# A change to a kernel

A Trainium2 kernel in raw Bass. Each change is traced through the code before it is run; then its result is given, and at the end why.

## The inputs

From the reference program:

~~~python
kernel_name = 'mk_prb_d1_jaxref_r8_ecc7ff'
_drawn_inputs = setup_inputs
def setup_inputs(seed: int=0):
    np.random.seed(seed)
    _w = jnp.asarray
    def _L0_attn_setup():
        import jax, jax.numpy as jnp
        import numpy as np
        D_MODEL = 256
        N_HEADS = 16
        N_KV = 4
        GROUP = N_HEADS // N_KV
        D_K = D_MODEL // N_HEADS
        D_V = D_MODEL // N_KV
        THETA = 10000.0
        Q_DIM = N_HEADS * D_K
        K_DIM = N_KV * D_K
        V_DIM = N_KV * D_V
        def _apply_rope(t, sin, cos):
            half = t.shape[-1] // 2
            x1, x2 = (t[..., :half], t[..., half:])
            rot = jnp.concatenate([-x2, x1], axis=-1)
            return t * cos + rot * sin
        key = jax.random.key(seed)
        k1, k2, k3 = jax.random.split(key, 3)
        x = jax.random.normal(k1, (2, 256, D_MODEL), dtype=jnp.float32)
        W_attn = jax.random.normal(k2, (D_MODEL, Q_DIM + K_DIM + V_DIM), dtype=jnp.float32) * 0.02
        W_out = jax.random.normal(k3, (N_HEADS * D_V, D_MODEL), dtype=jnp.float32) * 0.02
        b_out = jnp.zeros((D_MODEL,), dtype=jnp.float32)
        return {'x': x, 'W_attn': W_attn, 'W_out': W_out, 'b_out': b_out}
    _L0_attn_in = _L0_attn_setup()
    def _L0_ffn_setup():
        import jax, jax.numpy as jnp
        import numpy as np
        H, I, E, K = (256, 512, 8, 2)
        B, S = (1, 256)
        def _silu_mul(gu):
            d = gu.shape[-1] // 2
            return jax.nn.silu(gu[..., :d]) * gu[..., d:]
        key = jax.random.key(seed)
        ks = jax.random.split(key, 6)
        w_scale = 0.02
        return {'x': jax.random.normal(ks[0], (B, S, H), jnp.float32), 'gate_w': jax.random.normal(ks[1], (H, E), jnp.float32) * w_scale, 'base_gate_up': jax.random.normal(ks[2], (H, 2 * I), jnp.float32) * w_scale, 'base_down': jax.random.normal(ks[3], (I, H), jnp.float32) * w_scale, 'expert_gate_up': jax.random.normal(ks[4], (E, H, 2 * I), jnp.float32) * w_scale, 'expert_down': jax.random.normal(ks[5], (E, I, H), jnp.float32) * w_scale}
    _L0_ffn_in = _L0_ffn_setup()
    _d = {'L0_attn_x': _L0_attn_in['x'], 'L0_attn_W_attn': _L0_attn_in['W_attn'], 'L0_attn_W_out': _L0_attn_in['W_out'], 'L0_attn_b_out': _L0_attn_in['b_out'], 'L0_ffn_gate_w': _L0_ffn_in['gate_w'], 'L0_ffn_base_gate_up': _L0_ffn_in['base_gate_up'], 'L0_ffn_base_down': _L0_ffn_in['base_down'], 'L0_ffn_expert_gate_up': _L0_ffn_in['expert_gate_up'], 'L0_ffn_expert_down': _L0_ffn_in['expert_down']}
    _x0 = _d['L0_attn_x']
    _d['L0_attn_x'] = jax.random.normal(jax.random.fold_in(jax.random.key(seed), 1), (2, 1024, 256), dtype=_x0.dtype)
    del _x0
    return _d
def setup_inputs(seed=0):
    import zlib
    import numpy as np
    out = dict(_drawn_inputs(seed))
    spreads = {'L0_attn_b_out': (0.0, 0.789)}
    factors = {'L0_attn_W_attn': 8.0,
     'L0_attn_W_out': 8.0,
     'L0_ffn_gate_w': 3.873,
     'L0_ffn_expert_gate_up': 3.336,
     'L0_ffn_expert_down': 3.34,
     'L0_ffn_base_gate_up': 8.0,
     'L0_ffn_base_down': 8.0}
    for name, (base, spread) in spreads.items():
        noise = np.random.default_rng([zlib.crc32(name.encode()), seed]).standard_normal(out[name].shape)
        drawn = base * np.exp(spread * noise) if base else spread * noise
        out[name] = jnp.asarray(drawn.astype(out[name].dtype))
    for name, factor in factors.items():
        out[name] = (out[name] * factor).astype(out[name].dtype)
    return out
~~~

## The kernel

This version passes the check below. Parts that the changes do not touch are left out, as marked.

~~~python
from contextlib import ExitStack
import concourse.bass as bass
import concourse.mybir as mybir
P = 128
B, L, D = 2, 1024, 256
NH, NKV, DK, DV = 16, 4, 16, 64
E, I = 8, 512
TOK = B * L
NT = TOK // P
TB = L // P
KC = D // P
IC = I // P
NHK = NH + NKV
QK_COLS = NHK * DK
VG_COLS = NKV * DV + E
# ... lines 16 to 22 stand in the diff
GROUPS = B * NKV
QH = 512
QT = QH // P
UNITS = GROUPS * 2 * (L // QH)
EPS = 1e-5
SCALE = DK ** -0.5
C_ID, C_TRI, C_COS, C_SIN = 0, 128, 256, 384
# ... lines 30 to 33 left out
def build(nc, x, w_attn, w_out, b_out, gate_w, base_gu, base_dn, exp_gu, exp_dn, consts, out):
    F32, F32R, I32 = mybir.dt.float32, mybir.dt.float32r, mybir.dt.int32
    ALU, ACT, AX = mybir.AluOpType, mybir.ActivationFunctionType, mybir.AxisListType
    ds = bass.ds
    ctx = ExitStack()
# ... lines 39 to 44 stand in the diff
        yd = nc.dram_tensor("yd", (ROWS, D), F32, kind="Internal").ap()
        qd = nc.dram_tensor("qd", ((GROUPS + 1) * 2 * L, P), F32, kind="Internal").ap()
        kd = nc.dram_tensor("kd", ((GROUPS // 2 + 1) * L, 2 * ST), F32, kind="Internal").ap()
        vd = nc.dram_tensor("vd", ((GROUPS // 2 + 1) * L, 2 * DV), F32, kind="Internal").ap()
        cd = nc.dram_tensor("cd", ((UNITS + 1) * P, QH), F32, kind="Internal").ap()
        cst = sb("cst", [P, C_ALL])
        zero = sb("zero", [P, D])
        ones = sb("ones", [P, P])
        bias = sb("bias", [P, D])
        ident = cst[:, C_ID:C_ID + P]
        tri = cst[:, C_TRI:C_TRI + P]
# ... lines 56 to 66 stand in the diff
        ctx_nrm = big[:, 13312:14336].rearrange("p (r q) -> p r q", r=2)
        den = big[:, 14336:14848]
        rden = big[:, 14848:15360]
        y_pick = big[:, 15360:15360 + NT * 2 * D].rearrange("p (t s d) -> p t s d", t=NT, s=2)
        ct = big[:, 23552:27648].rearrange("p (r c q) -> p r c q", r=4, c=8)
        mid = sb("mid", [P, 4608])
        xs = mid[:, 0:NT * D].rearrange("p (t d) -> p t d", d=D)
# ... lines 74 to 84 stand in the diff
        rope_b = wrk[:, 3712:4352].rearrange("p (r h c) -> p r h c", r=2, h=NHK)
        roped = wrk[:, 4352:4992].rearrange("p (r h c) -> p r h c", r=2, h=NHK)
# ... lines 87 to 93 stand in the diff
        fy = wrk[:, 2560:2560 + 2 * D].rearrange("p (r d) -> p r d", r=2)
        fa = wrk[:, 3072:3072 + 2 * D].rearrange("p (r d) -> p r d", r=2)
        fb = wrk[:, 3584:3584 + 2 * D].rearrange("p (r d) -> p r d", r=2)
        xt_in = sb("xt_in", [P, 2, D])
        xT = sb("xT", [P, 2, D])
# ... lines 99 to 106 left out
        r_eq = sb("r_eq", [P, NT * E * E])
# ... lines 108 to 111 left out
        wts = sb("wts", [P, 4, NT])
        cum = sb("cum", [P, 2, 8 + NT, E])
        cumt = sb("cumt", [P, 2, 4 + E])
        ntl = sb("ntl", [P, E])
        slotf = sb("slotf", [P, NT, E])
# ... lines 117 to 128 stand in the diff
        s_bn, s_mv, s_veps, s_std, s_rstd = sem("bn_done"), sem("mv_done"), sem("veps_done"), sem("std_done"), sem("rstd_done")
        a_xn = sem("a_xn_ready")
        a_xl = sem("a_xn_tile")
        a_xtp, a_xt = sem("a_xT_in_psum"), sem("a_xT_ready")
        a_qk, a_vg = sem("a_qk_in_psum"), sem("a_vg_in_psum")
        a_vev = sem("a_v_evacuated")
        a_ra, a_rb = sem("a_rope_cos"), sem("a_rope_sin")
        a_ro, a_hi, a_lo = sem("a_roped"), sem("a_high_part"), sem("a_low_part")
        a_qst = [sem(f"a_qkv_stored{i}") for i in range(2)]
        r_ch, r_sel, r_cnt, r_d, r_e, r_pos = sem("r_chain"), sem("r_selected"), sem("r_counted"), sem("r_diff"), sem("r_exp"), sem("r_pos_ready")
        s_disp = sem("rows_dispatched")
        f_xl = [sem(f"f_x_loaded{i}") for i in range(2)]
        f_xtp, f_xt = sem("f_xT_in_psum"), sem("f_xT_ready")
        f_g, f_u, f_th, f_s, f_h = sem("f_gate_in_psum"), sem("f_up_in_psum"), sem("f_tanh"), sem("f_gate_silu"), sem("f_hidden")
        f_htp, f_ht, f_y, f_ye = sem("f_hT_in_psum"), sem("f_hT_ready"), sem("f_y_in_psum"), sem("f_y_evacuated")
        f_ys = [sem(f"f_y_stored{i}") for i in range(2)]
        t_q = [sem(f"t_q_loaded{i}") for i in range(4)]
        t_k, t_v = sem("t_k_loaded"), [sem(f"t_v_loaded{i}") for i in range(2)]
# ... lines 147 to 179 left out
        FILL_AGO = [3, 2, 4, 3, 3, 2, 4, 3]
        def misc_of(lu, slot):
            return [n for l, n in BODY if l == lu and SLOT[n] == slot]
# ... lines 183 to 195 stand in the diff
            sp.dma_start(cst[:, :], consts).then_inc(s_cst, 16)
            xv = x.rearrange("b (t p) d -> p (b t) d", p=P)
            for j in range(4):
                sp.dma_start(xs[:, 4 * j:4 * j + 4, :], xv[:, 4 * j:4 * j + 4, :]).then_inc(s_x[j], 16)
            sp.dma_start(w_in[:, :, 0:QK_COLS + NKV * DV], w_attn.rearrange("(k p) n -> p k n", p=P)).then_inc(s_win, 16)
            sp.dma_start(w_in[:, :, QK_COLS + NKV * DV:], gate_w.rearrange("(k p) n -> p k n", p=P)).then_inc(s_win, 16)
            sp.dma_start(bias[:, :], b_out.partition_broadcast(P)).then_inc(s_bias, 16)
            for b in range(B):
# ... lines 204 to 206 left out
                with sp.Fori(0, TB // 2) as i:
                    for h in range(2):
# ... lines 209 to 211 left out
                        sp.dma_start(vb[ds(row, P), :, :], v_out[:, h, :].rearrange("p (c d) -> p c d", c=NKV // 2)).then_inc(a_qst[h], 16)
# ... lines 213 to 278 left out
            for t in range(NT):
                b, tb = divmod(t, TB)
                half, q0 = divmod(tb, QT)
# ... lines 282 to 291 left out
                sp.dma_start(ct[:, t % 4, :, :], src[half, :, :, q0 * P:(q0 + 1) * P]).then_inc(o_ct[t % 4], 16)
# ... lines 293 to 297 left out
        def _(pool):
            nc.gpsimd.memset(zero[:, :], 0.0).then_inc(s_mem, 1)
            nc.gpsimd.memset(ones[:, :], 1.0).then_inc(s_mem, 1)
            nc.gpsimd.memset(stack[:, :, :, MCOL:], 0.0).then_inc(s_mem, 1)
            pool.wait_ge(s_mem, 3)
# ... lines 303 to 309 stand in the diff
                nc.gpsimd.tensor_scalar(xt_in[:, t, :], xs[:, t, :], 1.0, 0.0, ALU.mult, ALU.add).then_inc(a_xl, 1)
            for b in range(B):
                with pool.Fori(0, TB // 2 - b) as i:
                    for h in range(2):
# ... lines 314 to 316 left out
                        nc.gpsimd.tensor_tensor(xt_in[:, h:h + 1, :], xs[:, ds(t + 2, 1), :], zero[:, :].unsqueeze(1), ALU.add).then_inc(a_xl, 1)
                        pool.wait_ge(a_hi, 2 * t + 2)
                        nc.gpsimd.tensor_tensor(stack[:, h, 0:NH, 2 * DK:3 * DK].bitcast(F32R), roped[:, h, 0:NH, :],
                                                stack[:, h, 0:NH, 0:DK], ALU.subtract).then_inc(a_lo, 1)
                        nc.gpsimd.tensor_tensor(stack[:, h, NH:, DK:2 * DK].bitcast(F32R), roped[:, h, NH:, :],
                                                stack[:, h, NH:, 0:DK], ALU.subtract).then_inc(a_lo, 1)
            for t in (NT - 2, NT - 1):
                h = t % 2
                pool.wait_ge(a_hi, 2 * t + 2)
                nc.gpsimd.tensor_tensor(stack[:, h, 0:NH, 2 * DK:3 * DK].bitcast(F32R), roped[:, h, 0:NH, :],
                                        stack[:, h, 0:NH, 0:DK], ALU.subtract).then_inc(a_lo, 1)
                nc.gpsimd.tensor_tensor(stack[:, h, NH:, DK:2 * DK].bitcast(F32R), roped[:, h, NH:, :],
                                        stack[:, h, NH:, 0:DK], ALU.subtract).then_inc(a_lo, 1)
# ... lines 330 to 341 stand in the diff
            nc.gpsimd.memset(k_nat[:, :, 2 * ST:], 0.0).then_inc(t_kpad, 1)
            nc.gpsimd.memset(v_nat[:, 1, :, :], 0.0).then_inc(t_set, 1)
            pool.wait_ge(f_y, NF)
            nc.gpsimd.memset(acc[:, 1, :, :, :], 1.0).then_inc(t_set, 1)
            pool.sem_inc(t_add, 6)
            with pool.Fori(0, UNITS // 8) as it:
                for lu in range(8):
                    u2 = lu % 2
                    for a, (first, kt) in enumerate([(0, 1), (2, 3), (None, 4), (None, 5), (None, 6), (None, 7)]):
                        pool.wait_ge(t_e, at(it, lu, 8, kt + 3))
                        o = acc[:, u2, a % 2, :, :]
                        if first is None:
                            pool.wait_ge(t_add, at(it, lu, 6, 6 + a - 1))
                            nc.gpsimd.tensor_tensor(o, o, probs[:, kt, :, :], ALU.add).then_inc(t_add, 1)
                        else:
# ... lines 357 to 361 left out
                            nc.gpsimd.tensor_tensor(o, probs[:, first, :, :], probs[:, kt, :, :], ALU.add).then_inc(t_add, 1)
            for h in range(2):
                pool.wait_ge(f_ys[h], YS_ALL[h])
            for t in range(NT):
                for s in range(2):
                    pool.indirect_dma_start(y_pick[:, t, s, :], None, yd,
                                            bass.IndirectOffsetOnAxis(ap=pos[:, s, t:t + 1], axis=0)).then_inc(o_y[t % 4], 16)
                if t >= 3:
# ... lines 370 to 381 stand in the diff
                act.sem_inc(t_cst[h], 16)
                act.sem_inc(o_st[h], 16)
            act.sem_inc(t_e, 2)
            act.sem_inc(t_pv, 5)
            act.sem_inc(t_nrm, 2)
            def std_of(q):
                act.wait_ge(s_veps, q + 1)
# ... lines 389 to 397 stand in the diff
            def a_xT_out(t, h):
                act.wait_ge(a_xtp, t + 1)
                act.wait_ge(a_vg, t + 1)
                nc.scalar.activation(xT[:, h, :], bank[5 * h][:, 0:D], ACT.Copy).then_inc(a_xt, 1)
            def a_out(t, h, stored):
# ... lines 403 to 405 left out
                nc.scalar.activation(lg[:, ds(t, 1), :], bank[3 + h][:, NKV * DV:VG_COLS].unsqueeze(1), ACT.Copy).then_inc(a_vev, 1)
                act.wait_ge(a_ro, t + 3)
                nc.scalar.activation(stack[:, h, 0:NH, 0:2 * DK].rearrange("p h (c k) -> p h c k", c=2).bitcast(F32R),
                                     roped[:, h, 0:NH, :].unsqueeze(2).to_broadcast([P, NH, 2, DK]), ACT.Copy).then_inc(a_hi, 1)
                nc.scalar.activation(stack[:, h, NH:, 0:4 * DK].rearrange("p h (c k) -> p h c k", c=2)[:, :, :, 0:DK].bitcast(F32R),
                                     roped[:, h, NH:, :].unsqueeze(2).to_broadcast([P, NKV, 2, DK]), ACT.Copy).then_inc(a_hi, 1)
            a_xT_out(0, 0)
            for q in range(4):
                if q in (1, 2):
                    std_of(q + 1)
                with act.Fori(0, 2 - q // 3) as i:
                    for h in range(2):
# ... lines 418 to 423 stand in the diff
            act.dma_start(qd[GROUPS * 2 * L:, :].rearrange("(k p) d -> p k d", p=P),
                          zero[:, 0:P].unsqueeze(1).to_broadcast([P, 2 * L // P, P])).then_inc(s_zero, 16)
            act.dma_start(kd[GROUPS // 2 * L:, :].rearrange("(k p) d -> p k d", p=P),
                          zero[:, 0:2 * ST].unsqueeze(1).to_broadcast([P, L // P, 2 * ST])).then_inc(s_zero, 16)
            act.dma_start(vd[GROUPS // 2 * L:, :].rearrange("(k p) d -> p k d", p=P),
# ... lines 429 to 441 stand in the diff
            tanh(0, 0)
            ev_xT(1, 1)
            def act_step(n, h):
                tanh(n, h)
                ev_hT(n - 1, 1 - h)
                act.wait_ge(f_u, n)
                ev_xT(n + 1, 1 - h)
            for n in range(1, 5):
                act_step(n, n % 2)
                if n == 3:
                    act.wait_ge(r_d, 1)
                    nc.scalar.activation(wts[:, 1, :], wts[:, 0, :], ACT.Exp).then_inc(r_e, 1)
# ... lines 454 to 465 stand in the diff
            def ev_misc(it, lu, name):
                act.wait_ge(t_misc, misc_index(it, lu, name) + 1)
                if name == "T1":
                    dst = QT1[:, (lu + 3) % 2, :]
# ... lines 470 to 478 left out
                nc.scalar.activation(dst, ps_misc, ACT.Copy).then_inc(t_miscev, 1)
            ADDS = [1, 1, 2, 2, 3, 4, 5, 6]
            def act_gap(n, gap):
                item, _ = gaps.get((n, gap), ((0, 0), None))
                if isinstance(item[1], str):
# ... lines 484 to 497 stand in the diff
                    for m in range(4):
                        for name in misc_of(lu, 2 * m):
                            ev_misc(it, lu, name)
# ... lines 501 to 506 left out
                        if m == 0:
                            act.wait_ge(t_pv, at(it, lu, 8, 8))
                            act.wait_ge(t_nrm, at(it, lu, 1, 1))
                            nc.scalar.activation(ctx_raw[:, (lu + 1) % 2, :], ps_ctx, ACT.Copy).then_inc(t_cev, 1)
# ... lines 511 to 525 left out
        def _(dve):
            def layer_norm(q):
                tiles = range(4 * q, 4 * q + 4)
# ... lines 529 to 545 left out
            dve.wait_ge(s_cst, 16)
            for q in range(4):
                if q in (1, 2):
                    layer_norm(q + 1)
                with dve.Fori(0, 2) as i:
                    for h in range(2):
# ... lines 552 to 557 left out
                        sn = sinT[:, ds(tb, 1), :].to_broadcast([P, NHK, DK])
                        nc.vector.tensor_tensor(rope_a[:, h, :, :], qk, cs, ALU.mult).then_inc(a_ra, 1)
                        nc.vector.tensor_tensor(rope_b[:, h, :, 0:H2], qk[:, :, H2:], sn[:, :, 0:H2], ALU.mult).then_inc(a_rb, 1)
                        nc.vector.tensor_tensor(rope_b[:, h, :, H2:], qk[:, :, 0:H2], sn[:, :, H2:], ALU.mult).then_inc(a_rb, 1)
                        dve.wait_ge(a_ra, t + 1)
# ... lines 563 to 568 stand in the diff
            def gate_up(n, h):
# ... lines 570 to 578 stand in the diff
            steps = [0]
            def link(ins):
                steps[0] += 1
                ins.then_inc(r_ch, 1)
                dve.wait_ge(r_ch, steps[0])
            dve.wait_ge(a_vev, NT)
            dve.wait_ge(s_mem, 7)
# ... lines 586 to 589 left out
            c_end, x_end = 0, 1
# ... lines 591 to 621 left out
            def route_tiles():
# ... lines 623 to 629 left out
                for sh in (1, 2, 4):
                    link(V.tensor_tensor(cumt[:, 1 - s2, 4:], cumt[:, s2, 4:], cumt[:, s2, 4 - sh:4 + E - sh], ALU.add))
                    s2 = 1 - s2
            def route_experts():
                cm2 = r_eq[:, 0:XTILES * E].rearrange("p (k e) -> p k e", e=E)
# ... lines 635 to 641 stand in the diff
                link(V.tensor_tensor(slotf[:, :, :], cum[:, c_end, 8:, :], tmp[:, :, :], ALU.subtract))
                link(V.tensor_tensor(slotf[:, :, :], slotf[:, :, :], pre, ALU.add))
                link(V.tensor_tensor(slotf[:, :, :], slotf[:, :, :], ntl[:, :].unsqueeze(1).to_broadcast([P, NT, E]), ALU.add))
            def route_positions():
                for s in range(2):
                    link(V.tensor_tensor(tmp[:, :, :], sel[:, s, :, :], slotf[:, :, :], ALU.mult))
                    link(V.tensor_reduce(posf[:, s, :], tmp[:, :, :], AX.X, ALU.add))
# ... lines 649 to 656 stand in the diff
                part()
            n0 = len(between)
# ... lines 659 to 665 stand in the diff
                dve.wait_ge(t_p1, at(it, lu + 2, 16, j + 1))
                V.tensor_reduce(mpart[:, lu % 2, j:j + 1], ps_misc if it is None else bank[FILL_BANK[j % 8]], AX.X, ALU.max).then_inc(t_red, 1)
            def negmax(it, lu):
# ... lines 669 to 676 left out
            def normalise(it, lu):
                dve.wait_ge(t_rd, at(it, lu, 4, 4))
                dve.wait_ge(t_cev, at(it, lu, 1, 1))
                dve.wait_ge(t_cst[(lu + 1) % 2], 16 * (lu // 2) + 16 if it is None else it * 64 + (16 * (lu // 2) + 16))
                V.tensor_tensor(ctx_nrm[:, (lu + 1) % 2, :], ctx_raw[:, (lu + 1) % 2, :], rden, ALU.mult).then_inc(t_nrm, 1)
            def total(it, lu):
                dve.wait_ge(t_add, at(it, lu, 6, 6))
                a = acc[:, (lu - 1) % 2, :, :, :]
                V.tensor_tensor(a[:, 0, :, :], a[:, 0, :, :], a[:, 1, :, :], ALU.add).then_inc(t_sum, 1)
            def dve_gap(n, gap):
                item, _ = gaps.get((n, gap), ((0, ""), None))
                if not isinstance(item[1], str):
                    reduce(None, *item)
# ... lines 690 to 705 stand in the diff
            with dve.Fori(0, UNITS // 8) as it:
                for lu in range(8):
                    for m in range(4):
# ... lines 709 to 742 left out
        def _(pe):
            mm = nc.tensor.matmul
            tr = nc.tensor.transpose
            pe.wait_ge(s_cst, 16)
            pe.wait_ge(s_win, 32)
            def a_xT_in(t, h):
                pe.wait_ge(a_xl, t + 1)
                for k in range(KC):
                    last = tr(bank[5 * h][:, k * P:(k + 1) * P], xt_in[:, h, k * P:(k + 1) * P], ident)
                last.then_inc(a_xtp, 1)
            def a_project(t, h):
                pe.wait_ge(a_xt, t + 1)
                pe.wait_ge(a_ro, t + 1)
                for k in range(KC):
                    last = mm(bank[1 + h][:, 0:QK_COLS], xT[:, h, k * P:(k + 1) * P], w_in[:, k, 0:QK_COLS],
                              start=k == 0, stop=k == KC - 1)
                last.then_inc(a_qk, 1)
                for k in range(KC):
                    last = mm(bank[3 + h][:, 0:VG_COLS], xT[:, h, k * P:(k + 1) * P], w_in[:, k, QK_COLS:],
                              start=k == 0, stop=k == KC - 1)
                last.then_inc(a_vg, 1)
# ... lines 764 to 774 left out
            pe.wait_ge(a_vev, NT)
            def x_T(n, h, l):
                if l is None:
# ... lines 778 to 791 stand in the diff
                for k in range(IC):
                    last = tr(bank[5][:, k * P:(k + 1) * P], hid[:, h, k * P:(k + 1) * P], ident)
# ... lines 794 to 838 stand in the diff
                    pe.wait_ge(t_red, at(it, lu + 2, 16, 4 * ((SLOT[name] + 1) // 2) - 1))
                if name == "T1":
                    v = lu + 3
                    cnt = v // 4 * 16 + 16 if it is None else it * 32 + (v // 4 * 16 + 16)
                    pe.wait_ge(t_q[v % 4], cnt)
                    for j in range(QT):
                        last = tr(ps_misc[:, j * P:(j + 1) * P], q_nat[:, v % 4, j, :], ident)
                elif name == "T2":
                    v = lu + 1
                    pe.wait_ge(t_negm, at(it, v, 1, 1))
                    for j in range(QT):
                        last = tr(ps_misc[:, j * P:(j + 1) * P], q_nat[:, v % 4, j, :], ident)
                elif name == "DEN":
                    pe.wait_ge(t_sum, at(it, lu, 1, 1))
                    for e in range(2):
                        last = mm(ps_misc[e * DV:(e + 1) * DV, :], ones[:, 0:DV], acc[:, (lu - 1) % 2, 0, e, :],
                                  start=True, stop=True)
                else:
# ... lines 857 to 861 left out
                    for j in range(QT):
                        last = tr(ps_misc[:, j * P:(j + 1) * P], k_nat[:, (k % 2) * QT + j, c0:c0 + P], ident)
# ... lines 864 to 875 left out
            def scores(it, lu, kt):
# ... lines 877 to 880 left out
                for e in range(2):
                    last = mm(ps_s[kt % 2][:, e * 512:(e + 1) * 512], KT[:, g2, e, kt * P:(kt + 1) * P], QT2[:, lu % 2, :],
                              start=True, stop=True)
                last.then_inc(t_s, 1)
            def weighted(it, lu, kt, start, stop):
                g2 = lu // 4 % 2
                for e in range(2):
                    last = mm(ps_ctx[e * DV:(e + 1) * DV, :], v_nat[:, g2, kt, :], probs[:, kt, e, :], start=start, stop=stop)
                last.then_inc(t_pv, 1)
            def pe_gap(n, gap):
                item, before = gaps.get((n, gap), (None, None))
                if item is None:
                    return
                if before is not None and not isinstance(before[1], str):
                    pe.wait_ge(t_red, at(None, before[0] + 2, 16, before[1] + 1))
                elif before is not None:
                    pe.wait_ge(t_miscev, misc_index(None, *before) + 1)
                if isinstance(item[1], str):
                    misc(None, *item)
                else:
                    fill(None, *item)
# ... lines 902 to 922 stand in the diff
            pe.wait_ge(f_ye, NF)
            pe.wait_ge(t_set, 4)
# ... lines 925 to 956 left out
            for e in range(2):
                last = mm(ps_misc[e * DV:(e + 1) * DV, :], ones[:, 0:DV], acc[:, 1, 0, e, :], start=True, stop=True)
            last.then_inc(t_misc, 1)
            pe.wait_ge(o_w, 16)
            for t in range(NT):
# ... lines 962 to 965 left out
                for c in range(PAIRS):
                    last = mm(bank[h][:, 0:D], ct[:, t % 4, c, :], wo[:, c, :], start=c == 0, stop=c == PAIRS - 1)
                last.then_inc(o_mm, 1)
    return nc
def make_consts():
# ... lines 971 to 977 left out
    def tiles(a):
# ... lines 979 to 996 left out
        args.append(nc.dram_tensor(name, a.shape, mybir.dt.from_np(a.dtype), kind="ExternalInput").ap())
# ... lines 998 to 1003 left out
~~~

## The check

Each version is built for the chip and then run in the instruction-level simulator with its race detector on. The run must end, and the outputs must be finite and agree with the reference within bounds. A version can fail by a data race, a semaphore race, a deadlock, NaN or inf, wrong values, a read of memory that it has not written, or a refusal by the build. The simulator fills memory that was never written with NaN and refuses most reads of bytes that still belong to an earlier tile.

## Change 1, to the kernel above

~~~diff
--- before.py
+++ after.py
@@ -16,7 +16,8 @@
 XTILES = 2 * NT + E - 1
 NF = NT + XTILES
 ROWS = NF * P
-TAIL = 12
+RING = 4
+TAIL = 16
 ST = 64
 MCOL = 48
 PAIRS = NH // 2
@@ -39,6 +40,10 @@
     with ctx:
         def sb(name, shape, dt=F32):
             return ctx.enter_context(nc.sbuf_tensor(name, shape, dt))
+        def sb_both(name, shape):
+            with nc.sbuf_tensor(name + "_r", shape, F32R) as as_r:
+                pass
+            return sb(name, shape), as_r
         def sem(name):
             return ctx.enter_context(nc.semaphore(name))
         xd = nc.dram_tensor("xd", (ROWS, D), F32, kind="Internal").ap()
@@ -56,11 +61,9 @@
         cosT = cst[:, C_COS:C_COS + TB * DK].rearrange("p (t d) -> p t d", d=DK)
         sinT = cst[:, C_SIN:C_SIN + TB * DK].rearrange("p (t d) -> p t d", d=DK)
         tie = cst[:, C_TIE:C_TIE + E * E].rearrange("p (e f) -> p e f", f=E)
-        big = sb("big", [P, (E + 1) * (KC * 2 * I + IC * D)])
-        n_gu = (E + 1) * KC * 2 * I
-        w_gu = big[:, 0:n_gu]
-        w_dn = big[:, n_gu:n_gu + (E + 1) * IC * D]
         GU, DN = KC * 2 * I, IC * D
+        WS = GU + DN
+        big, ring = sb_both("big", [P, RING * 2 * WS + WS])
         probs = big[:, 0:8 * 2 * QH].rearrange("p (k h q) -> p k h q", k=8, h=2)
         acc = big[:, 8192:12288].rearrange("p (u a h q) -> p u a h q", u=2, a=2, h=2)
         ctx_raw = big[:, 12288:13312].rearrange("p (r q) -> p r q", r=2)
@@ -74,11 +77,19 @@
         q_nat = mid[:, 0:4 * QT * P].rearrange("p (r t c) -> p r t c", r=4, t=QT)
         k_nat = mid[:, 2048:2048 + TB * 3 * ST].rearrange("p (t c) -> p t c", t=TB)
         v_nat = mid[:, 3584:3584 + 2 * TB * DV].rearrange("p (r t d) -> p r t d", r=2, t=TB)
-        KT = sb("KT", [P, 2, 2, L], F32R)
-        QT1 = sb("QT1", [P, 2, QH], F32R)
-        QT2 = sb("QT2", [P, 2, QH], F32R)
-        w_in = sb("w_in", [P, KC, QK_COLS + VG_COLS])
-        wrk = sb("wrk", [P, 2 * (NHK * ST + NKV * DV + 3 * QK_COLS)])
+        KT_raw, KT = sb_both("KT", [P, 2, 2, L])
+        QT_raw, QTs = sb_both("QT", [P, 4, QH])
+        QT1 = QTs[:, 0:2, :]
+        QT2 = QTs[:, 2:4, :]
+        base_gu_w = KT[:, :, :, :].rearrange("p a b c -> p (a b c)")
+        base_dn_w = QTs[:, :, :].rearrange("p a c -> p (a c)")
+        base_gu_raw = KT_raw[:, :, :, :].rearrange("p a b c -> p (a b c)")
+        base_dn_raw = QT_raw[:, :, :].rearrange("p a c -> p (a c)")
+        w_in, w_in_r = sb_both("w_in", [P, KC, QK_COLS + VG_COLS])
+        hidT_lo = w_in_r[:, :, :].rearrange("p k n -> p (k n)")[:, 0:2 * I].rearrange("p (r c) -> p r c", r=2)
+        xT_hi = sb("xT_hi", [P, 2, D], F32R)
+        xT_lo = sb("xT_lo", [P, 2, D], F32R)
+        wrk, wrk_r = sb_both("wrk", [P, 2 * (NHK * ST + NKV * DV + 3 * QK_COLS)])
         stack = wrk[:, 0:2560].rearrange("p (r h c) -> p r h c", r=2, h=NHK)
         v_out = wrk[:, 2560:3072].rearrange("p (r c) -> p r c", r=2)
         rope_a = wrk[:, 3072:3712].rearrange("p (r h c) -> p r h c", r=2, h=NHK)
@@ -87,7 +98,7 @@
         gate_t = wrk[:, 0:1024].rearrange("p (r c) -> p r c", r=2)
         gate_s = wrk[:, 1024:2048].rearrange("p (r c) -> p r c", r=2)
         hid = wrk[:, 2048:3072].rearrange("p (r c) -> p r c", r=2)
-        hidT = wrk[:, 3072:4096].rearrange("p (r c) -> p r c", r=2)
+        hidT_hi = wrk_r[:, 3072:4096].rearrange("p (r c) -> p r c", r=2)
         y_sb = wrk[:, 4096:4608].rearrange("p (r c) -> p r c", r=2)
         wo = wrk[:, 0:8 * D].rearrange("p (c d) -> p c d", c=8)
         fx = wrk[:, 2048:2048 + 2 * D].rearrange("p (r d) -> p r d", r=2)
@@ -117,12 +128,18 @@
         posf = sb("posf", [P, 2, NT])
         pos = sb("pos", [P, 2, NT], I32)
         etf = sb("etf", [P, XTILES])
-        etab = sb("etab", [P, 2 + XTILES], I32)
+        nought = sb("nought", [P, 1])
+        eslot = sb("eslot", [P, XTILES], I32)
+        eready = sb("eready", [P, XTILES], I32)
+        efree = sb("efree", [P, E - RING], I32)
         ps_s = [ctx.enter_context(nc.psum_tensor(f"ps_s{i}", [P, 2 * 512], F32)) for i in range(2)]
         ps = [ctx.enter_context(nc.psum_tensor(f"ps{i}", [P, 512], F32)) for i in range(4, 8)]
         bank = [ps_s[0][:, 0:512], ps_s[0][:, 512:1024], ps_s[1][:, 0:512], ps_s[1][:, 512:1024]] + [p[:, :] for p in ps]
         ps_ctx, ps_misc = bank[6], bank[7]
-        s_cst, s_win, s_wbase, s_wexp, s_bias = sem("cst_in"), sem("w_in_in"), sem("w_base_in"), sem("w_experts_in"), sem("bias_in")
+        s_cst, s_win, s_wbase, s_bias = sem("cst_in"), sem("w_in_in"), sem("w_base_in"), sem("bias_in")
+        s_wexp = [sem(f"w_expert_in{i}") for i in range(E)]
+        w_free, w_hi, w_split, b_hi, b_split = sem("w_place_free"), sem("w_high_parts"), sem("w_expert_split"), sem("w_base_high"), sem("w_base_split")
+        r_tab, f_xtl, f_htl = sem("r_tables_ready"), sem("f_xT_low_ready"), sem("f_hT_low_ready")
         s_x = [sem(f"x_in{i}") for i in range(4)]
         s_mem = sem("constants_set")
         s_zero = sem("scratch_zeroed")
@@ -183,13 +200,18 @@
         def at(it, lu, per, plus=0):
             return per * lu + plus if it is None else it * (8 * per) + (per * lu + plus)
         YS_ALL = [16 + 16 * ((NF + 1 - h) // 2) for h in range(2)]
+        def base_part(q):
+            third = slice(q * DN, (q + 1) * DN) if q < 2 else slice(0, DN)
+            low = slice(third.start + (GU if q < 2 else DN), third.stop + (GU if q < 2 else DN))
+            raw, w = (base_gu_raw, base_gu_w) if q < 2 else (base_dn_raw, base_dn_w)
+            return raw[:, low], w[:, third], w[:, low]
         fills = [[(lu, j) for j in range(16)] for lu in (-2, -1)]
         items = PRO[:6] + fills[0] + PRO[6:] + fills[1]
         gaps = {}
         g = 0
         for k, item in enumerate(items):
-            gaps[divmod(4 * (NF - TAIL) + g, 4)] = (item, items[k - 1] if k else None)
-            g += 1 if k >= 6 else 2
+            gaps[divmod(3 * (NF - TAIL) + g, 3)] = (item, items[k - 1] if k else None)
+            g += 1
         block = ctx.enter_context(nc.Block())
         @block.sync
         def _(sp):
@@ -303,7 +325,7 @@
             nc.gpsimd.memset(stack[:, :, NH:, MCOL:MCOL + 1], 1.0).then_inc(s_mem, 1)
             nc.gpsimd.memset(cum[:, :, :, :], 0.0).then_inc(s_mem, 1)
             nc.gpsimd.memset(cumt[:, :, :], 0.0).then_inc(s_mem, 1)
-            nc.gpsimd.memset(etab[:, 0:2], E).then_inc(s_mem, 1)
+            nc.gpsimd.memset(nought[:, :], 0.0).then_inc(s_mem, 1)
             pool.wait_ge(s_mem, 7)
             pool.wait_ge(a_xn, 2)
             for t in range(2):
@@ -330,12 +352,33 @@
             for t in range(2):
                 pool.wait_ge(a_xtp, NT - 1 + t)
                 nc.gpsimd.tensor_scalar(xt_in[:, t, :], xs[:, t, :], 1.0, 0.0, ALU.mult, ALU.add).then_inc(a_xl, 1)
+            def split(e):
+                o = e % RING * 2 * WS
+                hi, lo, raw = ring[:, o:o + WS], ring[:, o + WS:o + 2 * WS], big[:, o + WS:o + 2 * WS]
+                pool.wait_ge(s_wexp[e], 32)
+                nc.gpsimd.tensor_scalar(hi, raw, 1.0, 0.0, ALU.mult, ALU.add).then_inc(w_hi, 1)
+                pool.wait_ge(w_hi, e + 1)
+                nc.gpsimd.tensor_tensor(lo, raw, hi.bitcast(F32), ALU.subtract).then_inc(w_split, 1)
+            for e in range(RING):
+                split(e)
             pool.wait_ge(s_zero, 16 * 7)
             pool.wait_ge(r_pos, 2)
             for t in range(NT):
                 for s in range(2):
                     pool.indirect_dma_start(xd, bass.IndirectOffsetOnAxis(ap=pos[:, s, t:t + 1], axis=0),
                                             xs[:, t, :], None).then_inc(s_disp, 16)
+            pool.wait_ge(r_tab, 3)
+            for e in range(RING, E):
+                tiles = pool.value_load(efree[0:1, e - RING:e - RING + 1], min_val=NT, max_val=NF)
+                pool.wait_ge(f_y, tiles)
+                nc.gpsimd.tensor_tensor(nought[:, :], nought[:, :], nought[:, :], ALU.add).then_inc(w_free, 1)
+                pool.wait_ge(w_free, e - RING + 1)
+                o = e % RING * 2 * WS + WS
+                pool.dma_start(big[:, o:o + GU].rearrange("p (k n) -> p k n", k=KC),
+                               exp_gu[e].rearrange("(k p) n -> p k n", p=P)).then_inc(s_wexp[e], 16)
+                pool.dma_start(big[:, o + GU:o + WS].rearrange("p (k n) -> p k n", k=IC),
+                               exp_dn[e].rearrange("(k p) n -> p k n", p=P)).then_inc(s_wexp[e], 16)
+                split(e)
             pool.wait_ge(s_disp, 16 * 2 * NT)
             pool.wait_ge(f_xtp, NT)
             nc.gpsimd.memset(k_nat[:, :, 0:ST], 0.0).then_inc(t_kpad, 1)
@@ -370,12 +413,12 @@
                     pool.wait_ge(o_y[(t - 3) % 4], 32 * ((t - 3) // 4 + 1))
         @block.scalar
         def _(act):
-            def load_gu(e):
-                act.dma_start(w_gu[:, ds(e * GU, GU)].rearrange("p (k n) -> p k n", k=KC),
-                              exp_gu[ds(e, 1), :, :].rearrange("e (k p) n -> p (e k) n", p=P)).then_inc(s_wexp, 16)
-            def load_dn(e):
-                act.dma_start(w_dn[:, ds(e * DN, DN)].rearrange("p (k n) -> p k n", k=IC),
-                              exp_dn[ds(e, 1), :, :].rearrange("e (k p) n -> p (e k) n", p=P)).then_inc(s_wexp, 16)
+            def load_expert(e):
+                o = e * 2 * WS + WS
+                act.dma_start(big[:, o:o + GU].rearrange("p (k n) -> p k n", k=KC),
+                              exp_gu[e].rearrange("(k p) n -> p k n", p=P)).then_inc(s_wexp[e], 16)
+                act.dma_start(big[:, o + GU:o + WS].rearrange("p (k n) -> p k n", k=IC),
+                              exp_dn[e].rearrange("(k p) n -> p k n", p=P)).then_inc(s_wexp[e], 16)
             for h in range(2):
                 act.sem_inc(a_qst[h], 16)
                 act.sem_inc(f_ys[h], 16)
@@ -389,9 +432,9 @@
                 nc.scalar.activation(std[:, 4 * q:4 * q + 4], veps[:, 4 * q:4 * q + 4], ACT.Sqrt).then_inc(s_std, 1)
             std_of(0)
             std_of(1)
-            act.dma_start(w_gu[:, E * GU:].rearrange("p (k n) -> p k n", k=KC),
+            act.dma_start(base_gu_raw[:, GU:].rearrange("p (k n) -> p k n", k=KC),
                           base_gu.rearrange("(k p) n -> p k n", p=P)).then_inc(s_wbase, 16)
-            act.dma_start(w_dn[:, E * DN:].rearrange("p (k n) -> p k n", k=IC),
+            act.dma_start(base_dn_raw[:, DN:].rearrange("p (k n) -> p k n", k=IC),
                           base_dn.rearrange("(k p) n -> p k n", p=P)).then_inc(s_wbase, 16)
             act.sem_inc(a_vg, 2)
             act.sem_inc(a_ro, 2)
@@ -418,6 +461,12 @@
                         t = i * 2 + (4 * q + h)
                         a_xT_out(t + 1, 1 - h)
                         a_out(t, h, i * 48 + (16 + 96 * q))
+                if q < 3:
+                    raw, hi, _ = base_part(q)
+                    act.wait_ge(s_wbase, 32)
+                    nc.scalar.activation(hi, raw, ACT.Copy).then_inc(b_hi, 1)
+                if q in (1, 2):
+                    load_expert(q - 1)
             a_xT_out(NT - 1, 1)
             a_out(NT - 2, 0, 16 + 48 * (NT // 2 - 1))
             a_out(NT - 1, 1, 16 + 48 * (NT // 2 - 1))
@@ -429,13 +478,13 @@
                           zero[:, 0:2 * DV].unsqueeze(1).to_broadcast([P, L // P, 2 * DV])).then_inc(s_zero, 16)
             def ev_xT(n, h):
                 act.wait_ge(f_xtp, n + 1)
-                nc.scalar.activation(xT[:, h, :], bank[0][:, 0:D], ACT.Copy).then_inc(f_xt, 1)
+                nc.scalar.activation(xT_hi[:, h, :], bank[0][:, 0:D], ACT.Copy).then_inc(f_xt, 1)
             def tanh(n, h):
                 act.wait_ge(f_g, n + 1)
                 nc.scalar.activation(gate_t[:, h, :], bank[1 + 2 * h], ACT.Tanh, scale=0.5).then_inc(f_th, 1)
             def ev_hT(n, h):
                 act.wait_ge(f_htp, n + 1)
-                nc.scalar.activation(hidT[:, h, :], bank[5], ACT.Copy).then_inc(f_ht, 1)
+                nc.scalar.activation(hidT_hi[:, h, :], bank[5], ACT.Copy).then_inc(f_ht, 1)
             ev_xT(0, 0)
             for h in range(2):
                 act.wait_ge(a_qst[h], 16 + 48 * (NT // 2))
@@ -454,12 +503,9 @@
                 k0, k1 = XTILES * (n - 1) // 4, XTILES * n // 4
                 act.dma_start(xd[TOK + k0 * P:TOK + k1 * P, :].rearrange("(k p) d -> p k d", p=P),
                               zero[:, :].unsqueeze(1).to_broadcast([P, k1 - k0, D])).then_inc(s_zero, 16)
-            with act.Fori(0, E // 2) as i:
-                for h in range(2):
-                    load_gu(i * 2 + h)
-                    load_dn(i * 2 + h)
-                    act_step(i * 2 + (5 + h), 1 - h)
-            n0 = 5 + E
+                if n > 2:
+                    load_expert(n - 1)
+            n0 = 5
             with act.Fori(0, (NF - TAIL - n0) // 2) as i:
                 for h in range(2):
                     act_step(i * 2 + (n0 + h), 1 - h)
@@ -484,14 +530,13 @@
                     ev_misc(None, *item)
             for n in range(NF - TAIL, NF):
                 tanh(n, n % 2)
+                ev_hT(n - 1, 1 - n % 2)
                 act_gap(n, 0)
-                ev_hT(n - 1, 1 - n % 2)
                 act_gap(n, 1)
-                act_gap(n, 2)
                 if n + 1 < NF:
                     act.wait_ge(f_u, n)
                     ev_xT(n + 1, 1 - n % 2)
-                act_gap(n, 3)
+                act_gap(n, 2)
             ev_hT(NF - 1, (NF - 1) % 2)
             with act.Fori(0, UNITS // 8) as it:
                 for lu in range(8):
@@ -563,6 +608,10 @@
                         dve.wait_ge(a_rb, 2 * t + 2)
                         dve.wait_ge(a_qst[h], i * 48 + (16 + 96 * q))
                         nc.vector.tensor_tensor(roped[:, h, :, :], rope_a[:, h, :, :], rope_b[:, h, :, :], ALU.add).then_inc(a_ro, 1)
+                if q < 3:
+                    raw, hi, lo = base_part(q)
+                    dve.wait_ge(b_hi, q + 1)
+                    nc.vector.tensor_tensor(lo, raw, hi.bitcast(F32), ALU.subtract).then_inc(b_split, 1)
             def gate_silu(n, h):
                 dve.wait_ge(f_th, n + 1)
                 V.scalar_tensor_tensor(gate_s[:, h, :], gate_t[:, h, :], 1.0, bank[1 + 2 * h], ALU.add, ALU.mult).then_inc(f_s, 1)
@@ -570,9 +619,12 @@
                 dve.wait_ge(f_s, n + 1)
                 dve.wait_ge(f_u, n + 1)
                 V.scalar_tensor_tensor(hid[:, h, :], gate_s[:, h, :], 0.5, bank[2 + 2 * h], ALU.mult, ALU.mult).then_inc(f_h, 1)
-            def gate(n, h):
-                gate_silu(n, h)
-                gate_up(n, h)
+            def low_xT(n, h):
+                dve.wait_ge(f_xt, n + 1)
+                V.tensor_tensor(xT_lo[:, h, :], bank[0][:, 0:D], xT_hi[:, h, :].bitcast(F32), ALU.subtract).then_inc(f_xtl, 1)
+            def low_hT(n, h):
+                dve.wait_ge(f_ht, n + 1)
+                V.tensor_tensor(hidT_lo[:, h, :], bank[5], hidT_hi[:, h, :].bitcast(F32), ALU.subtract).then_inc(f_htl, 1)
             def ev_y(n, h):
                 dve.wait_ge(f_y, n + 1)
                 V.tensor_copy(y_sb[:, h, :], bank[6][:, 0:D]).then_inc(f_ye, 1)
@@ -635,7 +687,12 @@
                 link(V.tensor_tensor(cm2, cumt[:, x_end, 4:].unsqueeze(1).to_broadcast([P, XTILES, E]),
                                      cst[:, C_TIX:C_TIX + XTILES].unsqueeze(2).to_broadcast([P, XTILES, E]), ALU.is_le))
                 link(V.tensor_reduce(etf[:, :], cm2, AX.X, ALU.add))
-                link(V.tensor_scalar(etab[:, 2:], etf[:, :], float(E - 1), None, ALU.min))
+                link(V.tensor_scalar(etf[:, :], etf[:, :], float(E - 1), None, ALU.min))
+                eq = r_eq[:, 0:XTILES]
+                link(V.tensor_scalar(eq, etf[:, :], float(RING), -float(RING), ALU.is_ge, ALU.mult))
+                V.tensor_tensor(eslot[:, :], etf[:, :], eq, ALU.add).then_inc(r_tab, 1)
+                V.tensor_scalar(eready[:, :], etf[:, :], 1.0, None, ALU.add).then_inc(r_tab, 1)
+                V.tensor_scalar(efree[:, :], cumt[:, x_end, 4:4 + E - RING], float(NT), None, ALU.add).then_inc(r_tab, 1)
             def route_slots():
                 link(V.tensor_tensor(ntl[:, :], cumt[:, x_end, 4:], ntl[:, :], ALU.subtract))
                 link(V.tensor_scalar(ntl[:, :], ntl[:, :], float(P), float(TOK), ALU.mult, ALU.add))
@@ -649,8 +706,13 @@
                     V.tensor_copy(pos[:, s, :], posf[:, s, :]).then_inc(r_pos, 1)
             between = [route_rank, route_rank2, route_select, route_counts, route_tiles, route_slots, route_positions,
                        route_experts, route_weights]
+            low_xT(0, 0)
             for n, part in enumerate(between):
-                gate(n, n % 2)
+                gate_silu(n, n % 2)
+                if n:
+                    low_hT(n - 1, (n - 1) % 2)
+                gate_up(n, n % 2)
+                low_xT(n + 1, (n + 1) % 2)
                 if n:
                     dve.wait_ge(f_ys[(n - 1) % 2], (n - 1) // 2 * 16 + 16)
                     ev_y(n - 1, (n - 1) % 2)
@@ -659,7 +721,10 @@
             with dve.Fori(0, (NF - TAIL - n0) // 2) as i:
                 for h in range(2):
                     n = i * 2 + (n0 + h)
-                    gate(n, (n0 + h) % 2)
+                    gate_silu(n, (n0 + h) % 2)
+                    low_hT(n - 1, (n0 + h - 1) % 2)
+                    gate_up(n, (n0 + h) % 2)
+                    low_xT(n + 1, (n0 + h - 1) % 2)
                     dve.wait_ge(f_ys[(n0 + h - 1) % 2], i * 16 + ((n0 + h - 1) // 2 * 16 + 16))
                     ev_y(n - 1, (n0 + h - 1) % 2)
             def reduce(it, lu, j):
@@ -690,16 +755,20 @@
                     if item[1] == 15:
                         negmax(None, item[0])
             for n in range(NF - TAIL, NF):
+                gate_silu(n, n % 2)
+                low_hT(n - 1, (n - 1) % 2)
                 dve_gap(n, 0)
-                gate_silu(n, n % 2)
+                gate_up(n, n % 2)
                 dve_gap(n, 1)
-                gate_up(n, n % 2)
-                dve_gap(n, 2)
+                if n + 1 < NF:
+                    low_xT(n + 1, (n + 1) % 2)
                 dve.wait_ge(f_ys[(n - 1) % 2], (n - 1) // 2 * 16 + 16)
                 ev_y(n - 1, (n - 1) % 2)
-                dve_gap(n, 3)
+                dve_gap(n, 2)
+            low_hT(NF - 1, (NF - 1) % 2)
             dve.wait_ge(f_ys[(NF - 1) % 2], (NF - 1) // 2 * 16 + 16)
             ev_y(NF - 1, (NF - 1) % 2)
+            dve.wait_ge(w_split, E)
             V.memset(probs[:, 6, :, :], 1.0).then_inc(t_set, 1)
             V.memset(probs[:, 7, :, :], 1.0).then_inc(t_set, 1)
             dve.wait_ge(t_set, 4)
@@ -778,14 +847,26 @@
                     pe.wait_ge(a_xl, NT + n + 1)
                 else:
                     pe.wait_ge(f_xl[h], l)
-                pe.wait_ge(f_xt, n)
+                if not (isinstance(n, int) and n == 0):
+                    pe.wait_ge(f_xt, n)
+                    pe.wait_ge(f_xtl, n)
                 for k in range(KC):
                     last = tr(bank[0][:, k * P:(k + 1) * P], xt_in[:, h, k * P:(k + 1) * P], ident)
                 last.then_inc(f_xtp, 1)
+            BASE = None
             def up(n, h, half, e):
+                pe.wait_ge(f_xt, n + 1)
+                pe.wait_ge(f_xtl, n + 1)
                 for k in range(KC):
-                    last = mm(bank[1 + 2 * h + half], xT[:, h, k * P:(k + 1) * P],
-                              w_gu[:, ds(e * GU + (k * 2 * I + half * I), I)], start=k == 0, stop=k == KC - 1)
+                    o = k * 2 * I + half * I
+                    if e is BASE:
+                        hi, lo = base_gu_w[:, o:o + I], base_gu_w[:, GU + o:GU + o + I]
+                    else:
+                        hi, lo = ring[:, ds(e * (2 * WS) + o, I)], ring[:, ds(e * (2 * WS) + (WS + o), I)]
+                    x_hi, x_lo = xT_hi[:, h, k * P:(k + 1) * P], xT_lo[:, h, k * P:(k + 1) * P]
+                    for j, (a, b) in enumerate([(x_hi, hi), (x_hi, lo), (x_lo, hi)]):
+                        last = mm(bank[1 + 2 * h + half], a, b,
+                                  start=k == 0 and j == 0, stop=k == KC - 1 and j == 2)
                 last.then_inc((f_g, f_u)[half], 1)
             def h_T(n, h):
                 pe.wait_ge(f_h, n + 1)
@@ -794,45 +875,59 @@
                 last.then_inc(f_htp, 1)
             def down(n, h, e):
                 pe.wait_ge(f_ht, n + 1)
+                pe.wait_ge(f_htl, n + 1)
                 for k in range(IC):
-                    last = mm(bank[6][:, 0:D], hidT[:, h, k * P:(k + 1) * P], w_dn[:, ds(e * DN + k * D, D)],
-                              start=k == 0, stop=k == IC - 1)
+                    o = k * D
+                    if e is BASE:
+                        hi, lo = base_dn_w[:, o:o + D], base_dn_w[:, DN + o:DN + o + D]
+                    else:
+                        hi, lo = ring[:, ds(e * (2 * WS) + (GU + o), D)], ring[:, ds(e * (2 * WS) + (WS + GU + o), D)]
+                    h_hi, h_lo = hidT_hi[:, h, k * P:(k + 1) * P], hidT_lo[:, h, k * P:(k + 1) * P]
+                    for j, (a, b) in enumerate([(h_hi, hi), (h_hi, lo), (h_lo, hi)]):
+                        last = mm(bank[6][:, 0:D], a, b,
+                                  start=k == 0 and j == 0, stop=k == IC - 1 and j == 2)
                 last.then_inc(f_y, 1)
             def step(n, h, xl, e, e_before):
-                pe.wait_ge(f_xt, n + 1)
                 up(n, h, 0, e)
                 h_T(n - 1, 1 - h)
                 up(n, h, 1, e)
                 x_T(n + 1, 1 - h, xl)
-                pe.wait_ge(f_ye, n - 1) if not isinstance(n, int) or n > 1 else None
+                if not (isinstance(n, int) and n == 1):
+                    pe.wait_ge(f_ye, n - 1)
                 down(n - 1, 1 - h, e_before)
-            pe.wait_ge(a_xl, NT + 1)
-            for k in range(KC):
-                last = tr(bank[0][:, k * P:(k + 1) * P], xt_in[:, 0, k * P:(k + 1) * P], ident)
-            last.then_inc(f_xtp, 1)
-            pe.wait_ge(f_xt, 1)
-            pe.wait_ge(s_wbase, 32)
-            up(0, 0, 0, E)
-            up(0, 0, 1, E)
+            x_T(0, 0, None)
+            pe.wait_ge(b_split, 3)
+            up(0, 0, 0, BASE)
+            up(0, 0, 1, BASE)
             x_T(1, 1, None)
             for n in range(1, 4):
-                step(n, n % 2, 16 * ((n + 1) // 2), E, E)
+                step(n, n % 2, 16 * ((n + 1) // 2), BASE, BASE)
             pe.wait_ge(r_sel, 1)
             pe.wait_ge(s_mem, 2)
             sflat = sel[:, 2, :, :].rearrange("p t e -> p (t e)")
             mm(bank[7][:, 0:NT * E], tri, sflat, start=True, stop=True)
             mm(bank[7][:, NT * E:2 * NT * E], ones[:, :], sflat, start=True, stop=True).then_inc(r_cnt, 1)
-            step(4, 0, 32, E, E)
+            step(4, 0, 32, BASE, BASE)
             with pe.Fori(0, (NT - 6) // 2) as i:
                 for h in range(2):
-                    step(i * 2 + (5 + h), 1 - h, i * 16 + 48, E, E)
-            pe.wait_ge(s_wexp, 16 * 2 * E)
-            pe.wait_ge(r_pos, 2)
-            with pe.Fori(0, (NF - TAIL - NT + 1) // 2) as i:
+                    step(i * 2 + (5 + h), 1 - h, i * 16 + 48, BASE, BASE)
+            step(NT - 1, 1, 16 * (NT // 2), BASE, BASE)
+            pe.wait_ge(r_tab, 3)
+            def slot_of(k):
+                return pe.value_load(eslot[0:1, k:k + 1] if isinstance(k, int) else eslot[0:1, ds(k, 1)],
+                                     min_val=0, max_val=RING - 1)
+            def experts_by(k):
+                return pe.value_load(eready[0:1, k:k + 1] if isinstance(k, int) else eready[0:1, ds(k, 1)],
+                                     min_val=1, max_val=E)
+            e1, split_by = slot_of(0), experts_by(0)
+            pe.wait_ge(w_split, split_by)
+            step(NT, 0, 16 * (NT // 2), e1, BASE)
+            with pe.Fori(0, (NF - TAIL - NT - 1) // 2) as i:
                 for h in range(2):
-                    e0 = pe.value_load(etab[0:1, ds(i * 2 + h, 1)], min_val=0, max_val=E)
-                    e1 = pe.value_load(etab[0:1, ds(i * 2 + (h + 1), 1)], min_val=0, max_val=E)
-                    step(i * 2 + (NT - 1 + h), 1 - h, i * 16 + 16 * (NT // 2), e1, e0)
+                    k = i * 2 + (1 + h)
+                    e0, e1, split_by = slot_of(i * 2 + h), slot_of(k), experts_by(k)
+                    pe.wait_ge(w_split, split_by)
+                    step(i * 2 + (NT + 1 + h), 1 - h, i * 16 + 16 * (NT // 2 + 1), e1, e0)
             def misc(it, lu, name):
                 pe.wait_ge(t_miscev, misc_index(it, lu, name)) if not (it is None and (lu, name) == PRO[0]) else None
                 if it is not None:
@@ -902,21 +997,19 @@
             pe.wait_ge(t_kpad, 2)
             for n in range(NF - TAIL, NF):
                 h = n % 2
-                e0 = pe.value_load(etab[0:1, n - NT + 1:n - NT + 2], min_val=0, max_val=E)
-                e1 = pe.value_load(etab[0:1, n - NT + 2:n - NT + 3], min_val=0, max_val=E)
-                pe.wait_ge(f_xt, n + 1)
+                k = n - NT
+                e0, e1, split_by = slot_of(k - 1), slot_of(k), experts_by(k)
+                pe.wait_ge(w_split, split_by)
                 up(n, h, 0, e1)
+                h_T(n - 1, 1 - h)
                 pe_gap(n, 0)
-                h_T(n - 1, 1 - h)
+                up(n, h, 1, e1)
                 pe_gap(n, 1)
-                up(n, h, 1, e1)
-                pe_gap(n, 2)
                 if n + 1 < NF:
                     x_T(n + 1, 1 - h, 16 * ((n + 1) // 2))
                 pe.wait_ge(f_ye, n - 1)
                 down(n - 1, 1 - h, e0)
-                pe_gap(n, 3)
-            pe.wait_ge(f_ht, NF - 1)
+                pe_gap(n, 2)
             h_T(NF - 1, (NF - 1) % 2)
             pe.wait_ge(f_ye, NF - 1)
             down(NF - 1, (NF - 1) % 2, e1)
~~~

### Trace

1. Hunks in order.
 - Constants: `RING = 4`, `TAIL` 12→16.
 - `sb_both`: F32 and F32R tensors over one place.
 - `big` becomes a 4-slot ring. `KT`, `QT1`/`QT2` also hold base weights; `w_in` also holds `hidT_lo`. New `xT_hi`, `xT_lo`; `hidT_hi` in `wrk`.
 - `etab` gives way to `eslot`, `eready`, `efree`, `nought`. Semaphores: `s_wexp[e]`, `w_free`, `w_hi`, `w_split`, `b_hi`, `b_split`, `r_tab`, `f_xtl`, `f_htl`.
 - `base_part`; three gaps per step.
 - Pool: `split(e)`, reloads of experts 4..7.
 - ACT: `load_expert`, base high parts, high evacuations of banks 0 and 5.
 - DVE: base low parts, `low_xT`, `low_hT`, table writes, new gap order, wait on `w_split`.
 - PE: three products per chunk, new waits, slot registers, regrouped steps.

2. Space. Old `big` is 9·3072 = 27648 floats. New: `RING * 2 * WS + WS` = 24576 + 3072 = 27648. `KT` stays 4096 floats; `QT` 4·512 equals the two old tensors. New `xT_hi` and `xT_lo` add 4 KiB per partition, and the tables a few hundred bytes. The total cannot be formed from the printed lines; growth is small. `sb_both` closes one allocation before opening another of equal size; both names denote the same bytes if the allocator reuses the released place, as a scoped allocation does.

3. Base weights. GU = 2048, DN = 1024. Raw loads fill `base_gu_raw[:, 2048:4096]` and `base_dn_raw[:, 1024:2048]`. `base_part(0)`: high 0:1024, raw/low 2048:3072. `base_part(1)`: 1024:2048 and 3072:4096. `base_part(2)`: 0:1024 and 1024:2048. All columns are covered. ACT waits `s_wbase` 32, DVE waits `b_hi` q+1, PE waits `b_split` 3. Every operand name is written before `up(0, 0, 0, BASE)`.

4. Can the DVE wait on `b_hi` lock with ACT inside the rope loop? After q=0 DVE has roped t=0..3. ACT's last trip there is `a_out(3)`, which waits `a_ro` 6; with the initial 2 that is four tiles, reached. `a_xT_out(4)` waits `a_vg` 5, that is tile 2 with the initial 2. `a_project(4)` waits `a_ro` 5, tile 2. ACT needs no rope of tile 4 before posting `b_hi`, and `std_of(q+1)` follows that post, as DVE's `layer_norm(q+1)` follows its split. No cycle.

5. Step counts: NF = 16 + 39 = 55, NF−TAIL = 39. ACT: n=1..4, then 17 pairs 5..38. DVE: nine parts 0..8, then 15 pairs 9..38. PE: 0, 1..3, 4, five pairs 5..14, step 15, step 16, 11 pairs 17..38, tail 39..54. All agree. `xl`: step 15 loads tile 16 with 128; step 17 loads tile 18 with 16·9 = 144; step 18 loads tile 19 with 144. Each is the count of that parity's loads, tile 2 being the first.

6. PSUM bank 0. `x_T(n)` waits `f_xt` n and `f_xtl` n, so the ACT copy and DVE subtraction of tile n−1 are both over. DVE reads only after `f_xt` n+1, so the two readers do not meet. For n=0, program order before is `pe.wait_ge(a_vev, NT)`, and ACT's `a_xT_out(15)` precedes its `a_out(15)`, so bank 0's older tiles are read.

7. Bank 5. `h_T(n)` comes in step n+1, after `down(n-1)`, which waited `f_ht` n and `f_htl` n. Both readers of tile n−1 are done. Closed for the tail also, where `h_T(n-1)` follows the prior `down`.

8. Does a new high or low buffer get overwritten early? `xT_hi[(n+1)%2]` was read by `up(n-1)`; ACT waits `f_u` n first. `xT_lo` follows `gate_up(n)`, which waited `f_u` n+1. `hidT_hi[n%2]` was read by `down(n-2)`, which PE issues before `h_T(n)`; the Trainium skill's TensorE page says matmuls complete in program order, so `f_htp` n+1 covers it. `hidT_lo` waits `f_ht`, later still. `hidT_lo` lies in `w_in[0:1024]` of 1168 columns; the projections are behind PE's `h_T(0)`.

9. Cycle over one middle step, n=20. PE: up0(20), h_T(19), up1(20), x_T(21), down(19). ACT: tanh(20), ev_hT(19), ev_xT(21). DVE: gate_silu(20), low_hT(19), gate_up(20), low_xT(21), ev_y(19). Each wait looks to something earlier in that order: `h_T(19)` needs gate_up(19), `x_T(21)` needs low_xT(20), `down(19)` needs `f_ye` 19, which is ev_y(18). No cycle. At n=0, `low_xT(0, 0)` precedes `gate_silu(0)`, and `up(0)` waits it.

10. Tables. `eq` = −4·(etf ≥ 4), so `eslot` = etf or etf−4, 0..3. `eready` = etf+1. `efree` = inclusive tile end + 16 for experts 0..3. Sources are linked before these writes; PE and Pool wait `r_tab` 3. Unused tiles clamp to expert 7, so tile 38 asks `w_split` 8.

11. First loads: experts 0, 1 after q=1, 2 on ACT, then 2, 3 at n=3, 4. Pool `split(0..3)` sits before dispatch. ACT reaching n=4 needs PE steps to 4, whose first two tiles were copied by Pool earlier and the rest come through `f_xl`. Pool's `s_zero` 112 has 3+4 DMAs. `load_expert` waits `s_wexp[e]` 32 = two DMAs with own semaphores.

12. Reload of expert 4 into slot 0: Pool waits `f_y` ≥ 16+end(0). The last tile index k < end(0) finishes at exactly that count, and its `down` is the last reader of slot 0. PE had waited `w_split` for expert 0, so Pool's own low write is covered too. `nought` and `w_free` complete before the DMA issues. In-place low subtraction follows `w_hi`; Pool works each partition on the same core, so no cross-core hazard arises.

13. Can PE wait on expert 4 before freeing slot 0? At its first tile n=16+end(3), `f_y` stands at n−1 = 15+end(3). The requirement 16+end(0) holds when experts 1..3 have a tile. With 4096 assignments over eight experts, about 512 each, it holds; the same shift covers 5..7.

14. `t_kpad` now follows `split(7)`, which needs `f_y` ≥ 16+end(3). PE waits `t_kpad` 2 before n=39, with `f_y` = 38. So end(3) must be ≤ 22. About 512 rows each gives 4 or 5 tiles, hence 16..20. The margin is real but data dependent. A wait by SP on that pad, if any, stands in left-out lines 213 to 278.

15. Tail gaps: 3·16 = 48 places. The old layout placed 12 + (items − 6) in 48, so items ≤ 42, which fits. Gap 0 on PE follows `h_T`, on ACT `ev_hT`, on DVE `low_hT`; gap 1 follows up1 and DVE's gate_up; gap 2 follows `down` and `ev_y`, with PE issuing `down(n-1)` first. Each earlier gap on DVE or ACT needs only prior PE work.

16. Reuse of the base weights' bytes by KT and QT starts at n=39, long after `down(15)` in step 16. `probs` memsets wait `w_split` 8 and follow `ev_y(54)`, hence `f_y` 55. Pool's `acc` memset waits `f_y` NF.

17. Legality: both matmul operands are F32R, written under F32R by ACT, DVE or Pool; Pool touches only SBUF; DVE's subtractions take at most one PSUM input, as the Trainium skill's PSUM page asks. PE now issues 48 `value_load`s in the tail against 24; no printed line shows how registers are returned.

18. Weighing: no fault found. The riskiest new access is Pool's reload into a ring slot, closed by `pool.wait_ge(f_y, tiles)` with the `w_split` wait on PE. Remaining doubt lies in the left-out SP waits, the register count and the load-balance margin. The forecast is a pass.

Verdict before the run: it passes the check (chance of passing: 72 in 100).

### Result

The version passed the check.

## Why change 1 passed

A near version failed with a semaphore race:

~~~text
SemaphoreRace: Pool (I-756) waits for semaphore $104 w_expert_in0 >= 32, which can be met by Activation (I-1524) (incremented it to 16), Activation (I-1525) (incremented it to 32) and also by Activation (I-1585) (incremented it to 48), Activation (I-1586) (incremented it to 64): on hardware the wait may pass after either.
~~~

From that version to this one (the hunks that bear on the fault; one other is left out):

~~~diff
--- before.py
+++ after.py
@@ -138,5 +138,5 @@
         ps_ctx, ps_misc = bank[6], bank[7]
         s_cst, s_win, s_wbase, s_bias = sem("cst_in"), sem("w_in_in"), sem("w_base_in"), sem("bias_in")
-        s_wexp = [sem(f"w_expert_in{i}") for i in range(2)]
+        s_wexp = [sem(f"w_expert_in{i}") for i in range(E)]
         w_free, w_hi, w_split, b_hi, b_split = sem("w_place_free"), sem("w_high_parts"), sem("w_expert_split"), sem("w_base_high"), sem("w_base_split")
         r_tab, f_xtl, f_htl = sem("r_tables_ready"), sem("f_xT_low_ready"), sem("f_hT_low_ready")
@@ -356,5 +356,5 @@
                 o = e % RING * 2 * WS
                 hi, lo, raw = ring[:, o:o + WS], ring[:, o + WS:o + 2 * WS], big[:, o + WS:o + 2 * WS]
-                pool.wait_ge(s_wexp[e // RING], 32 * (e % RING + 1))
+                pool.wait_ge(s_wexp[e], 32)
                 nc.gpsimd.tensor_scalar(hi, raw, 1.0, 0.0, ALU.mult, ALU.add).then_inc(w_hi, 1)
                 pool.wait_ge(w_hi, e + 1)
@@ -376,7 +376,7 @@
                 o = e % RING * 2 * WS + WS
                 pool.dma_start(big[:, o:o + GU].rearrange("p (k n) -> p k n", k=KC),
-                               exp_gu[e].rearrange("(k p) n -> p k n", p=P)).then_inc(s_wexp[1], 16)
+                               exp_gu[e].rearrange("(k p) n -> p k n", p=P)).then_inc(s_wexp[e], 16)
                 pool.dma_start(big[:, o + GU:o + WS].rearrange("p (k n) -> p k n", k=IC),
-                               exp_dn[e].rearrange("(k p) n -> p k n", p=P)).then_inc(s_wexp[1], 16)
+                               exp_dn[e].rearrange("(k p) n -> p k n", p=P)).then_inc(s_wexp[e], 16)
                 split(e)
             pool.wait_ge(s_disp, 16 * 2 * NT)
@@ -417,7 +417,7 @@
                 o = e * 2 * WS + WS
                 act.dma_start(big[:, o:o + GU].rearrange("p (k n) -> p k n", k=KC),
-                              exp_gu[e].rearrange("(k p) n -> p k n", p=P)).then_inc(s_wexp[0], 16)
+                              exp_gu[e].rearrange("(k p) n -> p k n", p=P)).then_inc(s_wexp[e], 16)
                 act.dma_start(big[:, o + GU:o + WS].rearrange("p (k n) -> p k n", k=IC),
-                              exp_dn[e].rearrange("(k p) n -> p k n", p=P)).then_inc(s_wexp[0], 16)
+                              exp_dn[e].rearrange("(k p) n -> p k n", p=P)).then_inc(s_wexp[e], 16)
             for h in range(2):
                 act.sem_inc(a_qst[h], 16)
~~~

Most easily broken were the expert loads. `load_expert` puts two 16-step DMAs per expert in flight on ACT, for four experts, and Pool must know that one expert's pair has landed. `pool.wait_ge(s_wexp[e], 32)` is safe because `s_wexp` now has E semaphores: 32 is the whole sum of that expert's two increments, so no other load can meet it.

The near version had two semaphores. Experts 0 to 3 all incremented `s_wexp[0]`, and the waits were `32 * (e % RING + 1)`. For expert 0 that is 32, while its own DMAs and later ones feed one count. The message says so for `w_expert_in0 >= 32`: I-1524 and I-1525 raise it to 16 and 32, I-1585 and I-1586 to 48 and 64. These are likely the pairs of experts 0 and 1.

The rule comes from the message and agrees with the Trainium skill's DMA page: engines finish independently, so increments of a later DMA can fill an earlier DMA's count. Reading raw weights too early on the chip was not run.

Pool's reloads shared `s_wexp[1]`; there `split(e)` follows each load before the next, yet the same edit separates them.

The trace in hindsight. The forecast was right. Step 11 touched the deciding point, the pair of DMAs on its own semaphore, in half a sentence, without asking what a shared count would allow; step 18 ranked the reload above it.

Step 11 is false in "`load_expert` waits `s_wexp[e]` 32": `load_expert` only increments it, 16 twice; the wait is Pool's, in `split`. Other counts recompute: 27648 floats, 55 tiles, 39 before the tail, 144 at step 17.

Step 2 rested on the allocator reusing the released place, steps 13 and 14 on an even expert load (end(3) ≤ 22), step 5 on left-out SP loads. The pass settles these, and step 17's register doubt, for the tested inputs.

To carry over. When several DMAs in flight announce separate pieces, check that every increment a wait does not count is ordered after that wait or after the increments it counts; otherwise give each piece its own semaphore, as here one per expert.
